# A change to a kernel

A Trainium2 kernel in raw Bass. Each change is traced through the code before it is run; then its result is given, and at the end why.

## The inputs

The reference program's inputs, by name, type and shape:

~~~text
dense_ctx: float32 [1024, 16]
ids: int32 [1024, 32]
tbl_0: float32 [1250, 64]
tbl_1: float32 [125000, 64]
tbl_2: float32 [1250, 64]
tbl_3: float32 [12500, 64]
tbl_4: float32 [12500, 64]
tbl_5: float32 [12500, 64]
tbl_6: float32 [1000, 64]
tbl_7: float32 [1250, 64]
tbl_8: float32 [125000, 64]
tbl_9: float32 [125000, 64]
tbl_10: float32 [1250, 64]
tbl_11: float32 [1000, 64]
tbl_12: float32 [1250, 64]
tbl_13: float32 [12500, 64]
tbl_14: float32 [1000, 64]
tbl_15: float32 [1250, 64]
tbl_16: float32 [1250, 64]
tbl_17: float32 [1000, 64]
tbl_18: float32 [12500, 64]
tbl_19: float32 [1000, 64]
tbl_20: float32 [1000, 64]
tbl_21: float32 [12500, 64]
tbl_22: float32 [1250, 64]
tbl_23: float32 [12500, 64]
tbl_24: float32 [1000, 64]
tbl_25: float32 [1250, 64]
tbl_26: float32 [1250, 64]
tbl_27: float32 [1000, 64]
tbl_28: float32 [1250, 64]
tbl_29: float32 [1250, 64]
tbl_30: float32 [1250, 64]
tbl_31: float32 [1250, 64]
W_top1: float32 [208, 512]
b_top1: float32 [512]
W_top2: float32 [512, 256]
b_top2: float32 [256]
W_top3: float32 [256, 1]
L0_rec_W0: float32 [128, 1024]
L0_rec_b0: float32 [128]
L0_rec_W1: float32 [128, 2048]
L0_rec_b1: float32 [128]
~~~

## The kernel

This version passes the check below.

~~~python
from contextlib import ExitStack
import concourse.bass as bass
from concourse import mybir
F32 = mybir.dt.float32
F32R = mybir.dt.float32r
I32 = mybir.dt.int32
ALU = mybir.AluOpType
ACT = mybir.ActivationFunctionType
AX = mybir.AxisListType
P = 128
B = 1024
F = 32
D = 64
O = 128
H = O // 2
DENSE = 16
H1, H2 = 512, 256
BC = B // P
DPC = 4
C = DPC * P
GPB = D // DPC
T = BC * GPB
SHIFTS = F // 2
SLOTS = [("L1", 0), ("L0", 0), ("L0", 1), ("L1", 1), ("L1", 2),
         ("L1", 3), ("L1", 4), ("L1", 5), ("L1", 6), ("L1", 7)]
NS = len(SLOTS)
LAG = 4
LOW_LAG = 2
NZ = 5
PLAIN = 12
LATE = 5
WHO_FIRST = "VNVNVNVNVN"
WHO = "VGGGVGGGVG"
SPREAD_FROM = PLAIN + 2
SPREAD_DMAS = 4
S_SQUARE = 1
S_STAGE = 3
S_STAGE_LOW = 2
S_TURN = 6
S_QUAD = 8
S_OUT1 = LAG - 1
S_L0_LAST = SLOTS.index(("L0", 1))
S_OUT0 = S_L0_LAST + LAG
def slots_of(t):
    if isinstance(t, int) and t < -1:
        return []
    if isinstance(t, int) and t < 0:
        return [s for s in range(NS) if SLOTS[s][0] == "L0"]
    if isinstance(t, int) and t == T - 1:
        return [s for s in range(NS) if SLOTS[s][0] == "L1"]
    return list(range(NS))
def who(t, s, first):
    return (WHO_FIRST if (t < PLAIN if isinstance(t, int) else first) else WHO)[s]
def spread(t, s, first):
    return s == 0 and (t >= SPREAD_FROM if isinstance(t, int) else not first)
def count(which, t, s, first):
    if isinstance(t, int):
        return sum(who(u, v, None) in which for u in range(-1, t + 1) for v in slots_of(u) if u < t or v <= s)
    t0 = 0 if first else PLAIN
    each = sum(w in which for w in (WHO_FIRST if first else WHO))
    return t * each + (count(which, t0, s, None) - t0 * each)
def cin_tower(nc, dense, ids, tables, w0, b0, w1, b1, wt1, bt1, wt2, bt2, wt3, x_rows, out):
    ctx = ExitStack()
    with ctx:
        def sb(name, shape, dt=F32):
            return ctx.enter_context(nc.sbuf_tensor(name, shape, dt))
        def ps(name, shape):
            return ctx.enter_context(nc.psum_tensor(name, shape, F32))
        def sem(name):
            return ctx.enter_context(nc.semaphore(name))
        emb = sb("emb", [P, BC * F, D])
        ids_sb = sb("ids_sb", [P, BC, F], I32)
        stage = sb("stage", [P, DPC, 2, 2, F], F32R)
        xhl0 = sb("xhl0", [P, C], F32R)
        xhl1 = sb("xhl1", [P, 2, C], F32R)
        x4 = sb("x4", [P, C])
        sq_r = sb("sq_r", [P, C], F32R)
        z = sb("z", [P, NZ, 2, C])
        z_hi = sb("z_hi", [P, NZ, 2, C], F32R)
        z_lo = sb("z_lo", [P, NZ, 2, C], F32R)
        hid2 = sb("hid2", [P, 2, C])
        direct = sb("direct", [P, C])
        rel1 = sb("rel1", [P, 2, C])
        acc0 = sb("acc0", [P, BC, C // 2])
        acc1 = sb("acc1", [P, BC, C // 2])
        ident = sb("ident", [P, P])
        ident_r = sb("ident_r", [P, P], F32R)
        sel_r = sb("sel_r", [P, F, H], F32R)
        rot_r = sb("rot_r", [P, SHIFTS, F], F32R)
        rep_r = sb("rep_r", [P, 4, F], F32R)
        w0_t = sb("w0_t", [P, SHIFTS // 4, O])
        w0_hi = sb("w0_hi", [P, SHIFTS // 4, O], F32R)
        w0_lo = sb("w0_lo", [P, SHIFTS // 4, O], F32R)
        w1_hi = sb("w1_hi", [P, F // 2, O], F32R)
        w1_lo = sb("w1_lo", [P, F // 2, O], F32R)
        w0_sq = sb("w0_sq", [P, O])
        w0_sq_r = sb("w0_sq_r", [P, O], F32R)
        w1_t = sb("w1_t", [P, F // 2, O])
        b0_sb = sb("b0_sb", [P, 1])
        b1_sb = sb("b1_sb", [P, 1])
        wt3_sb = sb("wt3_sb", [P, H2 // P])
        bt1_sb = sb("bt1_sb", [P, H1 // P])
        bt2_sb = sb("bt2_sb", [P, H2 // P])
        wt1a = sb("wt1a", [P, H1])
        scr = z[:, :, :, :].rearrange("p a b c -> p (a b c)")
        w0_sb, w0_sym = scr[:, 0:F * F], scr[:, F * F:2 * F * F]
        w0_pair = scr[:, 2 * F * F:2 * F * F + SHIFTS * F].rearrange("p (s i) -> p s i", i=F)
        w0_diag = scr[:, 3 * F * F:3 * F * F + P].rearrange("p (r i) -> p r i", i=F)
        fold = scr[:, 4 * F * F:4 * F * F + 2 * F]
        w1_sb = acc1[:, :, :].rearrange("p a b -> p (a b)")
        w1_mh = acc0[:, :, :].rearrange("p a b -> p (a b)")
        x_spread = w1_t[:, 0:2 * C // O, :].rearrange("p a b -> p (a b)").rearrange("p (a c) -> p a c", c=C)
        top = emb[:, :, :].rearrange("p a d -> p (a d)")
        feat_a, feat_b = top[:, 0:B], top[:, B:2 * B]
        h1_sb = top[:, 2 * B:2 * B + 4 * B].rearrange("p (k b) -> p k b", b=B)
        h2_sb = top[:, 6 * B:8 * B].rearrange("p (k b) -> p k b", b=B)
        y_sb = top[0:1, 8 * B:9 * B]
        odd_feat = top[:, 9 * B:10 * B]
        off = LATE * F * D
        wt1b = top[:, off:off + H1]
        off += H1
        wt2_sb = top[:, off:off + H1 // P * H2].rearrange("p (k n) -> p k n", n=H2)
        off += H1 // P * H2
        dense_sb = top[:, off:off + BC * DENSE].rearrange("p (c f) -> p c f", f=DENSE)
        pair = [ps(f"pair{i}", [P, 2, C]) for i in range(2)]
        p_out1 = ps("p_out1", [P, 2, C])
        p_out0 = ps("p_out0", [P, C])
        p_x = ps("p_x", [P, C])
        ids_loaded = sem("ids_loaded")
        w_loaded = sem("w_loaded")
        top_loaded = sem("top_loaded")
        gathered = [sem(f"gathered{i}") for i in range(BC)]
        emb_ready = sem("emb_ready")
        pool_made = sem("pool_made")
        ident_ready = sem("ident_ready")
        consts_ready = sem("consts_ready")
        w0_added = sem("w0_added")
        w0_folded = sem("w0_folded")
        w_turned = sem("w_turned")
        w_copied = sem("w_copied")
        acc_cleared = sem("acc_cleared")
        hi_staged = sem("hi_staged")
        w_split = sem("w_split")
        sq_ready = sem("sq_ready")
        zh_ready = sem("zh_ready")
        zl_vector = sem("zl_vector")
        zl_pool = sem("zl_pool")
        staged = sem("staged")
        transposed = sem("transposed")
        xhl0_ready = sem("xhl0_ready")
        xhl1_ready = sem("xhl1_ready")
        squared = sem("squared")
        quad_ready = sem("quad_ready")
        x4_ready = sem("x4_ready")
        x_rows_stored = sem("x_rows_stored")
        x_spread_loaded = sem("x_spread_loaded")
        selected = sem("selected")
        z_ready = sem("z_ready")
        contracted = sem("contracted")
        out0_ready = sem("out0_ready")
        hid_ready = sem("hid_ready")
        direct_ready = sem("direct_ready")
        direct_used = sem("direct_used")
        rel1_ready = sem("rel1_ready")
        rel1_used = sem("rel1_used")
        odd_summed = sem("odd_summed")
        dense_turned = sem("dense_turned")
        feat_cleared = sem("feat_cleared")
        feat_ready = sem("feat_ready")
        dense_ready = sem("dense_ready")
        top_mm = sem("top_mm")
        top_act = sem("top_act")
        stored = sem("stored")
        block = ctx.enter_context(nc.Block())
        def steps(eng, step):
            for t in (-2, -1, 0, 1):
                step(t)
            with eng.Fori(1, PLAIN // 2, 1) as i:
                step(2 * i, 0, True)
                step(2 * i + 1, 1, True)
            step(PLAIN)
            step(PLAIN + 1)
            with eng.Fori(PLAIN // 2 + 1, T // 2 - 1, 1) as i:
                step(2 * i, 0, False)
                step(2 * i + 1, 1, False)
            step(T - 2)
            step(T - 1)
        def has(t, k):
            return not isinstance(t, int) or 0 <= t + k < T
        BATCHES = [1, 4, 4, 4, 4, 4]
        TOP_ACTS = 2 * (H1 // P) + 2 * (H2 // P) + 2
        def turned(n):
            return pair[n % 2][:, 0, :]
        TOP_BANKS = [pair[0][:, 0, :], pair[0][:, 1, :], pair[1][:, 0, :], pair[1][:, 1, :]]
        def top_bank(n):
            return TOP_BANKS[n % 4]
        def pos(t, s):
            if isinstance(t, int):
                return count("NVG", t, s, None) - 1
            return t * NS + (pos(0, s))
        def at(t, p, s, n):
            return pos(t, s) % n if isinstance(t, int) else (p * NS + pos(0, s)) % n
        def lagged(t, p, first, n, lag):
            slots = slots_of(t)
            if n >= lag:
                return t, p, first, slots[n - lag]
            if isinstance(t, int) and t < 1:
                before = [(u, u % 2, None, s) for u in range(0, t) for s in slots_of(u)]
                k = len(before) - lag + n
                return before[k] if k >= 0 else None
            return t - 1, 1 - p, first, NS - lag + n
        def rest(t, lag):
            return [(t, t % 2, None, s) for s in slots_of(t)[-lag:]] if t in (-1, T - 1) else []
        W_LOADS = 4
        TOP_LOADS = 8
        def stage_low(eng, t):
            eng.wait_ge(hi_staged, t + 1)
            src = emb[:, bass.ds((t // GPB) * F, F), bass.ds((t % GPB) * DPC, DPC)].rearrange("p f d -> p d f")
            eng.tensor_tensor(stage[:, :, :, 1, :], src.unsqueeze(2).to_broadcast([P, DPC, 2, F]),
                              stage[:, :, :, 0, :], ALU.subtract).then_inc(staged, 1)
        @block.sync
        def _(sp):
            sp.dma_start(ids_sb[:, :, :], ids.rearrange("(c p) f -> p c f", p=P)).then_inc(ids_loaded, 16)
            sp.dma_start(w0_sb, w0).then_inc(w_loaded, 16)
            sp.dma_start(w1_sb, w1).then_inc(w_loaded, 16)
            sp.dma_start(b0_sb[:, :], b0.rearrange("(p a) -> p a", a=1)).then_inc(w_loaded, 16)
            sp.dma_start(b1_sb[:, :], b1.rearrange("(p a) -> p a", a=1)).then_inc(w_loaded, 16)
            sp.wait_ge(feat_cleared, 1)
            sp.dma_start(wt1a[0:DENSE, :], wt1[O + H:O + H + DENSE, :]).then_inc(top_loaded, 16)
            sp.dma_start(wt1a[H:P, :], wt1[0:H, :]).then_inc(top_loaded, 16)
            sp.dma_start(wt3_sb[:, :], wt3.rearrange("(k p) n -> p (k n)", p=P),
                         allow_slow_non_contiguous=True).then_inc(top_loaded, 16)
            sp.dma_start(bt1_sb[:, :], bt1.rearrange("(k p) -> p k", p=P),
                         allow_slow_non_contiguous=True).then_inc(top_loaded, 16)
            sp.dma_start(bt2_sb[:, :], bt2.rearrange("(k p) -> p k", p=P),
                         allow_slow_non_contiguous=True).then_inc(top_loaded, 16)
            def load_spread(t):
                n = t - SPREAD_FROM
                sp.wait_ge(x4_ready, t + 1)
                if not isinstance(t, int):
                    sp.wait_ge(x_spread_loaded, 16 * SPREAD_DMAS * n)
                sp.dma_start(x_rows, x4[0:4, :]).then_inc(x_rows_stored, 16)
                sp.wait_ge(x_rows_stored, 16 * (n + 1))
                if isinstance(t, int):
                    sp.wait_ge(contracted, pos(PLAIN - 1, NS - 1) + 1)
                else:
                    sp.wait_ge(z_ready, pos(t - 1, 0) + 1)
                for m in range(SPREAD_DMAS):
                    sp.dma_start(x_spread[(m % 2) * H:(m % 2 + 1) * H, m // 2, :],
                                 x_rows[m, :].partition_broadcast(H)).then_inc(x_spread_loaded, 16)
            load_spread(SPREAD_FROM)
            with sp.Fori(SPREAD_FROM + 1, T, 1) as t:
                load_spread(t)
            sp.wait_ge(staged, (LATE + 1) * GPB)
            sp.dma_start(wt1b[:, :], wt1[H:H + O, :]).then_inc(top_loaded, 16)
            sp.dma_start(wt2_sb[:, :, :], wt2.rearrange("(k p) n -> p k n", p=P)).then_inc(top_loaded, 16)
            sp.dma_start(dense_sb[:, :, :], dense.rearrange("(c p) f -> p c f", p=P)).then_inc(top_loaded, 16)
            sp.wait_ge(top_act, TOP_ACTS)
            sp.dma_start(out.rearrange("b a -> a b"), y_sb).then_inc(stored, 16)
            sp.wait_ge(stored, 16)
        @block.gpsimd
        def _(pool):
            def gather(c, fields):
                for f in fields:
                    pool.indirect_dma_start(
                        emb[:, c * F + f, :], None, tables[f],
                        bass.IndirectOffsetOnAxis(ap=ids_sb[:, c, f:f + 1], axis=0),
                    ).then_inc(gathered[c], 16)
            EARLY = 3
            made = [0]
            def after(ins):
                made[0] += 1
                ins.then_inc(pool_made, 1)
                pool.wait_ge(pool_made, made[0])
            after(pool.memset(ident[:, :], 0.0))
            pool.affine_select(out=ident[:, :], in_=ident[:, :], compare_op=ALU.not_equal, fill=1.0, base=0,
                               pattern=[[-1, P]], channel_multiplier=1).then_inc(ident_ready, 1)
            after(pool.memset(fold[:, :], 0.0))
            for base in range(F, -P, -F):
                after(pool.affine_select(out=fold[:, :], in_=fold[:, :], compare_op=ALU.not_equal, fill=1.0,
                                         base=base, pattern=[[-1, 2 * F]], channel_multiplier=1))
            pool.tensor_copy(fold[:, 0:1], fold[:, 0:1]).then_inc(ident_ready, 1)
            pool.wait_ge(ids_loaded, 16)
            gather(0, range(F))
            for c in range(BC):
                if c + 1 < BC:
                    gather(c + 1, range(EARLY))
                pool.wait_ge(gathered[c], 16 * F)
                pool.sem_inc(emb_ready, 1)
                if c + 1 < BC:
                    gather(c + 1, range(EARLY, F))
            def low_part(t, p, first, s):
                if who(t, s, first) != "G":
                    return
                pool.wait_ge(zh_ready, count("VG", t, s, first))
                buf = at(t, p, s, NZ)
                pool.tensor_tensor(z_lo[:, buf, :, :], z[:, buf, :, :], z_hi[:, buf, :, :],
                                   ALU.subtract).then_inc(zl_pool, 1)
            def step(t, p=None, first=None):
                p = t % 2 if p is None else p
                for s in range(NS):
                    if s in slots_of(t):
                        low_part(t, p, first, s)
                    if s == S_STAGE_LOW and has(t, 2):
                        stage_low(pool, t + 2)
            step(PLAIN)
            step(PLAIN + 1)
            with pool.Fori(PLAIN // 2 + 1, T // 2 - 1, 1) as i:
                step(2 * i, 0, False)
                step(2 * i + 1, 1, False)
            pool.wait_ge(staged, GPB)
            pool.memset(feat_a[:, :], 0.0).then_inc(feat_cleared, 1)
            step(T - 2)
            step(T - 1)
        @block.scalar
        def _(act):
            act.wait_ge(w_loaded, 16 * W_LOADS)
            for n in range(len(BATCHES)):
                act.wait_ge(w_turned, n + 1)
                width = BATCHES[n] * O
                if n == 0:
                    full, high = w0_sq[:, :], w0_sq_r[:, :]
                elif n == 1:
                    full, high = (w[:, :, :].rearrange("p a b -> p (a b)") for w in (w0_t, w0_hi))
                else:
                    full, high = (w[:, 4 * (n - 2):4 * (n - 1), :].rearrange("p a b -> p (a b)")
                                  for w in (w1_t, w1_hi))
                nc.scalar.copy(full, turned(n)[:, 0:width]).then_inc(w_copied, 1)
                nc.scalar.copy(high, turned(n)[:, 0:width]).then_inc(w_copied, 1)
            def stage_high(t):
                act.wait_ge(emb_ready, t // GPB + 1)
                if not isinstance(t, int) or t > 0:
                    act.wait_ge(transposed, t)
                src = emb[:, bass.ds((t // GPB) * F, F), bass.ds((t % GPB) * DPC, DPC)].rearrange("p f d -> p d f")
                nc.scalar.copy(stage[:, :, :, 0, :],
                               src.unsqueeze(2).to_broadcast([P, DPC, 2, F])).then_inc(hi_staged, 1)
            def copy_xhl0(t):
                act.wait_ge(transposed, t + 1)
                if not isinstance(t, int) or t > 0:
                    act.wait_ge(selected, pos(t - 2, S_L0_LAST) + 1)
                nc.scalar.copy(xhl0[:, :], p_x[:, :]).then_inc(xhl0_ready, 1)
            def copy_xhl1(t, p):
                act.wait_ge(xhl0_ready, t + 1)
                if not isinstance(t, int) or t > 1:
                    act.wait_ge(selected, pos(t - 2, NS - 1) + 1)
                nc.scalar.copy(xhl1[:, p, :], xhl0[:, :]).then_inc(xhl1_ready, 1)
            def copy_x4(t, first):
                act.wait_ge(quad_ready, t + 1)
                if not isinstance(t, int) or t > 0:
                    act.wait_ge(z_ready, pos(t - 2, S_L0_LAST) + 1)
                if spread(t - 1, 0, first):
                    act.wait_ge(x_rows_stored, 16 * (t - SPREAD_FROM))
                nc.scalar.copy(x4[:, :], p_x[:, :]).then_inc(x4_ready, 1)
                act.wait_ge(x4_ready, t + 1)
                nc.scalar.activation(p_x[:, :], p_x[:, :], ACT.Square).then_inc(squared, 1)
            def square_high(t):
                act.wait_ge(squared, 2 * t + 1)
                if not isinstance(t, int) or t > 0:
                    act.wait_ge(out0_ready, t)
                nc.scalar.copy(sq_r[:, :], p_x[:, :]).then_inc(squared, 1)
            def relu_out0(t, p):
                act.wait_ge(out0_ready, t + 1)
                if not isinstance(t, int) or t > 1:
                    act.wait_ge(z_ready, pos(t - 2, NS - 1) + 1)
                nc.scalar.activation(hid2[0:H, p, :], p_out0[0:H, :], ACT.Relu,
                                     bias=b0_sb[0:H, :]).then_inc(hid_ready, 1)
                nc.scalar.activation(hid2[H:P, p, :], p_out0[0:H, :], ACT.Relu,
                                     bias=b0_sb[0:H, :]).then_inc(hid_ready, 1)
            def relu_direct(t, p):
                if not isinstance(t, int) or t > 1:
                    act.wait_ge(direct_used, t - p)
                rows = slice(0, H) if p else slice(H, P)
                nc.scalar.activation(direct[rows, :], p_out0[H:P, :], ACT.Relu,
                                     bias=b0_sb[H:P, :]).then_inc(direct_ready, 1)
            def relu_out1(t, p):
                act.wait_ge(contracted, pos(t, NS - 1) + 1)
                if not isinstance(t, int) or t > 1:
                    act.wait_ge(rel1_used, 2 * (t - 1))
                nc.scalar.activation(rel1[:, p, :], p_out1[:, p, :], ACT.Relu,
                                     bias=b1_sb[:, :]).then_inc(rel1_ready, 1)
            def high_part(t, p, first, s):
                if who(t, s, first) == "N":
                    return
                act.wait_ge(z_ready, pos(t, s) + 1)
                if not isinstance(t, int) or pos(t, s) >= NZ:
                    act.wait_ge(contracted, pos(t, s) + 1 - NZ)
                buf = at(t, p, s, NZ)
                nc.scalar.copy(z_hi[:, buf, :, :], z[:, buf, :, :]).then_inc(zh_ready, 1)
            def step(t, p=None, first=None):
                p = t % 2 if p is None else p
                for s in range(NS):
                    if s in slots_of(t):
                        high_part(t, p, first, s)
                    if s == 0 and has(t, 0):
                        relu_direct(t, p)
                    if s == S_SQUARE and has(t, 1):
                        square_high(t + 1)
                    if s == 2 and has(t, 1):
                        copy_xhl1(t + 1, 1 - p)
                    if s == S_STAGE and has(t, 2):
                        stage_high(t + 2)
                    if s == S_OUT1 and has(t, -1):
                        relu_out1(t - 1, 1 - p)
                    if s == S_TURN and has(t, 2):
                        copy_xhl0(t + 2)
                    if s == S_OUT0 + 1 and has(t, 1):
                        relu_out0(t + 1, 1 - p)
                    if s == S_QUAD + 1 and has(t, 2):
                        copy_x4(t + 2, first)
            steps(act, step)
            relu_out1(T - 1, (T - 1) % 2)
            done = 0
            act.wait_ge(top_loaded, 16 * TOP_LOADS)
            act.wait_ge(feat_cleared, 2)
            for half in range(2):
                act.wait_ge(dense_turned, half + 1)
                nc.scalar.copy(feat_a[0:DENSE, half * C:(half + 1) * C],
                               p_out0[0:DENSE, :] if half == 0 else p_x[0:DENSE, :]).then_inc(dense_ready, 1)
            for half in range(2):
                cols = slice(half * C, (half + 1) * C)
                for k in range(H1 // P):
                    done += 1
                    act.wait_ge(top_mm, done)
                    nc.scalar.activation(h1_sb[:, k, cols], top_bank(done - 1), ACT.Relu,
                                         bias=bt1_sb[:, k:k + 1]).then_inc(top_act, 1)
            for half in range(2):
                cols = slice(half * C, (half + 1) * C)
                for k in range(H2 // P):
                    done += 1
                    act.wait_ge(top_mm, done)
                    nc.scalar.activation(h2_sb[:, k, cols], top_bank(done - 1), ACT.Relu,
                                         bias=bt2_sb[:, k:k + 1]).then_inc(top_act, 1)
            for half in range(2):
                done += 1
                act.wait_ge(top_mm, done)
                nc.scalar.copy(y_sb[:, half * C:(half + 1) * C],
                               top_bank(done - 1)[0:1, :]).then_inc(top_act, 1)
        EARLIER, LAST = slice(0, BC - 1), slice(BC - 1, BC)
        @block.vector
        def _(dve):
            nc.vector.memset(wt1a[:, :], 0.0).then_inc(feat_cleared, 1)
            dve.wait_ge(ident_ready, 2)
            nc.vector.tensor_copy(ident_r[:, :], ident[:, :])
            nc.vector.tensor_copy(sel_r[:, :, :], fold[:, 0:F].unsqueeze(2).to_broadcast([P, F, H]))
            for s in range(SHIFTS):
                nc.vector.tensor_copy(rot_r[:, s, :], fold[:, s + 1:s + 1 + F])
            nc.vector.tensor_copy(rep_r[:, :, :],
                                  fold[:, 0:F].unsqueeze(1).to_broadcast([P, 4, F])).then_inc(consts_ready, 1)
            dve.wait_ge(w_loaded, 16 * W_LOADS)
            v = w0_sb.rearrange("p (i j) -> p i j", j=F)
            nc.vector.tensor_tensor(w0_sym.rearrange("p (i j) -> p i j", j=F), v,
                                    w0_sb.rearrange("p (i j) -> p j i", j=F), ALU.add).then_inc(w0_added, 1)
            nc.vector.tensor_copy(w1_mh.rearrange("p (m h) -> p m h", h=H),
                                  w1_sb.rearrange("p (h m) -> p m h", m=F))
            for r in range(4):
                nc.vector.tensor_scalar(w0_diag[:, r, :], w0_sb[:, 0:F * F:F + 1], 1.0, None, ALU.mult)
            dve.wait_ge(w0_added, 1)
            for s in range(1, SHIFTS + 1):
                scale = 0.5 if s == SHIFTS else 1.0
                split = F - s
                nc.vector.tensor_scalar(w0_pair[:, s - 1, 0:split], w0_sym[:, s:s + (F + 1) * (split - 1) + 1:F + 1],
                                        scale, None, ALU.mult)
                start = (F + 1) * split + s - F
                last = nc.vector.tensor_scalar(w0_pair[:, s - 1, split:F],
                                               w0_sym[:, start:start + (F + 1) * (s - 1) + 1:F + 1],
                                               scale, None, ALU.mult)
            last.then_inc(w0_folded, 1)
            for n in range(len(BATCHES)):
                dve.wait_ge(w_copied, 2 * (n + 1))
                if n == 0:
                    for q in (1, 3):
                        rows = slice(q * F, (q + 1) * F)
                        last = nc.vector.tensor_tensor(w0_sq_r[rows, :], w0_sq[rows, :], w0_sq_r[rows, :],
                                                       ALU.subtract)
                elif n == 1:
                    last = nc.vector.tensor_tensor(w0_lo[:, :, :], w0_t[:, :, :], w0_hi[:, :, :], ALU.subtract)
                else:
                    k = slice(4 * (n - 2), 4 * (n - 1))
                    last = nc.vector.tensor_tensor(w1_lo[:, k, :], w1_t[:, k, :], w1_hi[:, k, :], ALU.subtract)
                last.then_inc(w_split, 1)
            def squares_low(t):
                dve.wait_ge(squared, 2 * (t + 1))
                nc.vector.tensor_tensor(sq_r[H:P, :], p_x[H:P, :], sq_r[H:P, :], ALU.subtract).then_inc(sq_ready, 1)
            def multiply(t, p, first, s, other):
                g = pos(t, s)
                if spread(t, s, first):
                    rows = x_spread
                    dve.wait_ge(x_spread_loaded, 16 * SPREAD_DMAS * (t - SPREAD_FROM + 1))
                else:
                    rows = pair[at(t, p, s, 2)]
                    dve.wait_ge(selected, g + 1)
                if not isinstance(t, int) or g >= NZ:
                    dve.wait_ge(contracted, g + 1 - NZ)
                nc.vector.tensor_tensor(z[:, at(t, p, s, NZ), :, :], rows[:, :, :],
                                        other.unsqueeze(1).to_broadcast([P, 2, C]),
                                        ALU.mult).then_inc(z_ready, 1)
            def low_part(entry, a):
                if entry is None or who(entry[0], entry[3], entry[2]) != "V":
                    return
                t, p, first, s = entry
                dve.wait_ge(zh_ready, count("VG", t, s, first))
                buf = at(t, p, s, NZ)
                nc.vector.tensor_tensor(z_lo[:, buf, a, :], z[:, buf, a, :], z_hi[:, buf, a, :],
                                        ALU.subtract).then_inc(zl_vector, 1)
            def add_up(t, before, acc, src, used):
                for half in range(2):
                    if half or not isinstance(t, int) or before > 0:
                        dve.wait_ge(used, before + half)
                    dst = acc[:, bass.ds(t // GPB, 1), :]
                    nc.vector.tensor_tensor(dst, dst, src[:, half * (C // 2):(half + 1) * (C // 2)].unsqueeze(1),
                                            ALU.add).then_inc(used, 1)
            def add_direct(t):
                dve.wait_ge(direct_ready, t + 1)
                add_up(t, t - 1, acc0, direct, direct_used)
            def add_rel1(t, p):
                dve.wait_ge(rel1_ready, t + 1)
                add_up(t, 2 * t, acc1, rel1[:, p, :], rel1_used)
            def dim_sums(dst, acc, groups):
                return nc.vector.tensor_reduce(dst[:, groups.start * P:groups.stop * P].rearrange("p (c b) -> p c b", b=P),
                                               acc[:, groups, :].rearrange("p c (d b) -> p c b d", b=P),
                                               AX.X, ALU.add)
            def even_sums(groups, chunks):
                dve.wait_ge(feat_cleared, 2)
                dve.wait_ge(direct_used, chunks)
                dim_sums(feat_a[H:P, :], acc0[H:P, :, :], groups)
            def odd_sums(groups):
                dim_sums(odd_feat[H:P, :], acc0[0:H, :, :], groups).then_inc(odd_summed, 1)
            def both_sums(groups, n):
                dve.wait_ge(odd_summed, n)
                cols = slice(groups.start * P, groups.stop * P)
                nc.vector.tensor_tensor(feat_a[H:P, cols], feat_a[H:P, cols], odd_feat[H:P, cols],
                                        ALU.add).then_inc(feat_ready, 1)
            def rel1_sums(groups, chunks):
                dve.wait_ge(rel1_used, 2 * chunks)
                dim_sums(feat_b, acc1, groups).then_inc(feat_ready, 1)
            dve.wait_ge(w_turned, len(BATCHES))
            nc.vector.memset(acc0[:, :, :], 0.0).then_inc(acc_cleared, 1)
            nc.vector.memset(acc1[:, :, :], 0.0).then_inc(acc_cleared, 1)
            dve.wait_ge(acc_cleared, 2)
            def step(t, p=None, first=None):
                p = t % 2 if p is None else p
                slots = slots_of(t)
                for s in range(NS):
                    if s in slots:
                        kind, k = SLOTS[s]
                        if (kind, k) == ("L1", 0):
                            dve.wait_ge(hid_ready, 2 * (t + 1))
                        if (kind, k) == ("L0", 0):
                            dve.wait_ge(x4_ready, t + 2)
                        multiply(t, p, first, s, x4[:, :] if kind == "L0" else hid2[:, p, :])
                        for a in (1, 0):
                            low_part(lagged(t, p, first, slots.index(s), LOW_LAG + a), a)
                    if s == S_SQUARE + 3 and has(t, 1):
                        squares_low(t + 1)
                    if s == S_STAGE + 2 and has(t, 2) and (t < PLAIN if isinstance(t, int) else first):
                        stage_low(dve, t + 2)
                    if isinstance(t, int) and (t, s) == (T - 2, 1):
                        even_sums(EARLIER, T - GPB)
                    if isinstance(t, int) and (t, s) == (T - 2, 5):
                        odd_sums(EARLIER)
                    if isinstance(t, int) and (t, s) == (T - 2, 9):
                        both_sums(EARLIER, 1)
                    if isinstance(t, int) and (t, s) == (T - 1, 5):
                        rel1_sums(EARLIER, T - GPB)
                    if s == 8 and p == 1 and has(t, 0):
                        add_direct(t)
                    if s == 7 and has(t, -1):
                        add_rel1(t - 1, 1 - p)
                if isinstance(t, int):
                    left = rest(t, LOW_LAG + 1)
                    for i, entry in enumerate(left):
                        for a in range(2):
                            if a == 1 or len(left) <= LOW_LAG or i > 0:
                                low_part(entry, a)
            steps(dve, step)
            even_sums(LAST, T)
            odd_sums(LAST)
            both_sums(LAST, 2)
            add_rel1(T - 1, (T - 1) % 2)
            rel1_sums(LAST, T)
        @block.tensor
        def _(pe):
            pe.wait_ge(ident_ready, 1)
            pe.wait_ge(w0_folded, 1)
            for n, batch in enumerate(BATCHES):
                if n >= 2:
                    pe.wait_ge(w_copied, 2 * (n - 1))
                for a in range(batch):
                    if n == 0:
                        src = w0_diag.rearrange("p r i -> p (r i)")
                    elif n == 1:
                        src = w0_pair[:, 4 * a:4 * a + 4, :].rearrange("p s i -> p (s i)")
                    else:
                        j = 4 * (n - 2) + a
                        src = w1_mh[:, j * P:(j + 1) * P]
                    last = nc.tensor.transpose(turned(n)[:, a * O:(a + 1) * O], src, ident[:, :])
                last.then_inc(w_turned, 1)
            pe.wait_ge(w_copied, 2 * len(BATCHES))
            pe.wait_ge(w_split, len(BATCHES))
            pe.wait_ge(consts_ready, 1)
            def transpose_chunk(t):
                pe.wait_ge(staged, t + 1)
                if not isinstance(t, int) or t > 0:
                    pe.wait_ge(sq_ready, t)
                for d in range(DPC):
                    last = nc.tensor.matmul(p_x[:, d * P:(d + 1) * P], stage[:, d, :, :, :].rearrange("p c l f -> p (c l f)"), ident_r[:, :],
                                            start=True, stop=True)
                last.then_inc(transposed, 1)
            def quadruple(t):
                pe.wait_ge(xhl0_ready, t + 1)
                nc.tensor.matmul(p_x[:, :], rep_r[0:2 * F, :, :].rearrange("p r i -> p (r i)"), xhl0[0:2 * F, :],
                                 start=True, stop=True).then_inc(quad_ready, 1)
            def select(t, p, first, s):
                kind, k = SLOTS[s]
                g = pos(t, s)
                x = xhl1[:, p, :] if kind == "L1" else xhl0[:, :]
                if spread(t, s, first):
                    return
                if (kind, k) == ("L1", 1 if spread(t, 0, first) else 0):
                    pe.wait_ge(xhl1_ready, t + 1)
                if not isinstance(t, int) or g >= 2:
                    pe.wait_ge(z_ready, g - 1)
                for a in range(2):
                    rows = slice(a * 2 * F, (a + 1) * 2 * F)
                    j = 2 * k + a
                    pick = (sel_r[rows, 2 * j:2 * j + 2, :] if kind == "L1" else rot_r[rows, 4 * j:4 * j + 4, :]
                            ).rearrange("p a b -> p (a b)")
                    last = nc.tensor.matmul(pair[at(t, p, s, 2)][:, a, :], pick, x[rows, :],
                                            start=True, stop=True)
                after_spread = slots_of(t).index(s) == 1 and spread(t, 0, first)
                last.then_inc(selected, 2 if after_spread else 1)
            def squares(t):
                pe.wait_ge(sq_ready, t + 1)
                nc.tensor.matmul(p_out0[:, :], w0_sq_r[:, :], sq_r[:, :], start=False,
                                 stop=True).then_inc(out0_ready, 1)
            def contract(entry):
                if entry is None:
                    return
                t, p, first, s = entry
                kind, k = SLOTS[s]
                if (kind, k) == ("L0", 0) and (not isinstance(t, int) or t >= 0):
                    pe.wait_ge(direct_ready, t + 1)
                if (kind, k) == ("L1", 0) and (not isinstance(t, int) or t > 1):
                    pe.wait_ge(rel1_ready, t - 1)
                maker = who(t, s, first)
                if maker == "N":
                    pe.wait_ge(z_ready, pos(t, s) + 1)
                else:
                    pe.wait_ge(zh_ready, count("VG", t, s, first))
                buf = at(t, p, s, NZ)
                full, high, low = (w1_t, w1_hi, w1_lo) if kind == "L1" else (w0_t, w0_hi, w0_lo)
                dst = p_out1[:, p, :] if kind == "L1" else p_out0[:, :]
                tiles = F // 2 if kind == "L1" else SHIFTS // 4
                work = []
                for a in range(2):
                    j = 2 * k + a
                    if maker == "N":
                        work.append((full[:, j, :], z[:, buf, a, :], a, False))
                    else:
                        work += [(w[:, j, :], z_hi[:, buf, a, :], a, False) for w in (high, low)]
                if maker != "N":
                    work += [(high[:, 2 * k + a, :], z_lo[:, buf, a, :], a, True) for a in range(2)]
                for i, (w, x, a, x_low) in enumerate(work):
                    if maker == "V" and x_low:
                        pe.wait_ge(zl_vector, 2 * count("V", t, s, first) - 1 + a)
                    if maker == "G" and x_low and a == 0:
                        pe.wait_ge(zl_pool, count("G", t, s, first))
                    last = nc.tensor.matmul(dst, w, x, start=(k == 0 and i == 0),
                                            stop=(kind == "L1" and 2 * k + 2 == tiles and i == len(work) - 1))
                last.then_inc(contracted, 1)
                if (kind, k) == ("L0", 1):
                    squares(t + 1)
            def step(t, p=None, first=None):
                p = t % 2 if p is None else p
                slots = slots_of(t)
                for s in range(NS):
                    if s in slots:
                        select(t, p, first, s)
                        contract(lagged(t, p, first, slots.index(s), LAG))
                    if s == S_TURN and has(t, 2):
                        transpose_chunk(t + 2)
                    if s == S_QUAD and has(t, 2):
                        quadruple(t + 2)
                for entry in rest(t, LAG) if isinstance(t, int) else []:
                    contract(entry)
            steps(pe, step)
            pe.wait_ge(top_loaded, 16 * TOP_LOADS)
            pe.wait_ge(direct_ready, T)
            pe.wait_ge(sq_ready, T)
            for c in range(BC):
                bank = p_out0 if c < 4 else p_x
                last = nc.tensor.transpose(bank[0:DENSE, (c % 4) * P:(c % 4 + 1) * P], dense_sb[:, c, :], ident[:, :])
                if c % 4 == 3:
                    last.then_inc(dense_turned, 1)
            done = 0
            for half in range(2):
                pe.wait_ge(feat_ready, 2 + 2 * half)
                pe.wait_ge(dense_ready, half + 1)
                cols = slice(half * C, (half + 1) * C)
                for k in range(H1 // P):
                    if done >= 4:
                        pe.wait_ge(top_act, done - 3)
                    nc.tensor.matmul(top_bank(done), wt1a[:, k * P:(k + 1) * P], feat_a[:, cols], start=True, stop=False)
                    nc.tensor.matmul(top_bank(done), wt1b[:, k * P:(k + 1) * P], feat_b[:, cols], start=False,
                                     stop=True).then_inc(top_mm, 1)
                    done += 1
            for half in range(2):
                cols = slice(half * C, (half + 1) * C)
                for k in range(H2 // P):
                    pe.wait_ge(top_act, max(done - 3, 4 * (half + 1)))
                    for q in range(H1 // P):
                        last = nc.tensor.matmul(top_bank(done), wt2_sb[:, q, k * P:(k + 1) * P], h1_sb[:, q, cols],
                                                start=(q == 0), stop=(q == H1 // P - 1))
                    last.then_inc(top_mm, 1)
                    done += 1
            for half in range(2):
                cols = slice(half * C, (half + 1) * C)
                pe.wait_ge(top_act, max(done - 3, 8 + 2 * (half + 1)))
                for q in range(H2 // P):
                    last = nc.tensor.matmul(top_bank(done)[0:1, :], wt3_sb[:, q:q + 1], h2_sb[:, q, cols],
                                            start=(q == 0), stop=(q == H2 // P - 1))
                last.then_inc(top_mm, 1)
                done += 1
_FIRST = ["dense_ctx", "ids"]
_TABLES = [f"tbl_{i}" for i in range(F)]
_REST = ["L0_rec_W0", "L0_rec_b0", "L0_rec_W1", "L0_rec_b1", "W_top1", "b_top1", "W_top2", "b_top2", "W_top3"]
def kernel(**inputs):
    import numpy as np
    import concourse.bacc as bacc
    from concourse.bass_utils import run_bass_kernel_spmd
    nc = bacc.Bacc("TRN2", target_bir_lowering=False, num_devices=1)
    arrays, aps = {}, {}
    for name in _FIRST + _TABLES + _REST:
        a = np.ascontiguousarray(inputs[name])
        arrays[f"in_{name}"] = a
        aps[name] = nc.dram_tensor(f"in_{name}", a.shape, mybir.dt.from_np(a.dtype), kind="ExternalInput").ap()
    x_rows = nc.dram_tensor("x_rows", (4, C), F32, kind="Internal").ap()
    out = nc.dram_tensor("out_y", (B, 1), F32, kind="ExternalOutput").ap()
    cin_tower(nc, aps["dense_ctx"], aps["ids"], [aps[n] for n in _TABLES], *[aps[n] for n in _REST], x_rows, out)
    return run_bass_kernel_spmd(nc, [arrays], core_ids=[0]).results[0]["out_y"]
~~~

## The check

Each version is built for the chip and then run in the instruction-level simulator with its race detector on. The run must end, and the outputs must be finite and agree with the reference within bounds. A version can fail by a data race, a semaphore race, a deadlock, NaN or inf, wrong values, a read of memory that it has not written, or a refusal by the build. The simulator fills memory that was never written with NaN and refuses most reads of bytes that still belong to an earlier tile.

## Change 1, to the kernel above

~~~diff
--- before.py
+++ after.py
@@ -31,8 +31,10 @@
 LATE = 5
 WHO_FIRST = "VNVNVNVNVN"
 WHO = "VGGGVGGGVG"
+SPREAD = (SLOTS.index(("L1", 0)), SLOTS.index(("L1", 1)))
 SPREAD_FROM = PLAIN + 2
 SPREAD_DMAS = 4
+ROWS_SPREAD = len(SPREAD) * SPREAD_DMAS
 S_SQUARE = 1
 S_STAGE = 3
 S_STAGE_LOW = 2
@@ -52,7 +54,7 @@
 def who(t, s, first):
     return (WHO_FIRST if (t < PLAIN if isinstance(t, int) else first) else WHO)[s]
 def spread(t, s, first):
-    return s == 0 and (t >= SPREAD_FROM if isinstance(t, int) else not first)
+    return s in SPREAD and (t >= SPREAD_FROM if isinstance(t, int) else not first)
 def count(which, t, s, first):
     if isinstance(t, int):
         return sum(who(u, v, None) in which for u in range(-1, t + 1) for v in slots_of(u) if u < t or v <= s)
@@ -109,7 +111,8 @@
         fold = scr[:, 4 * F * F:4 * F * F + 2 * F]
         w1_sb = acc1[:, :, :].rearrange("p a b -> p (a b)")
         w1_mh = acc0[:, :, :].rearrange("p a b -> p (a b)")
-        x_spread = w1_t[:, 0:2 * C // O, :].rearrange("p a b -> p (a b)").rearrange("p (a c) -> p a c", c=C)
+        x_spread = w1_t[:, 0:2 * len(SPREAD) * C // O, :].rearrange("p a b -> p (a b)").rearrange(
+            "p (n a c) -> p n a c", c=C, a=2)
         top = emb[:, :, :].rearrange("p a d -> p (a d)")
         feat_a, feat_b = top[:, 0:B], top[:, B:2 * B]
         h1_sb = top[:, 2 * B:2 * B + 4 * B].rearrange("p (k b) -> p k b", b=B)
@@ -153,7 +156,7 @@
         quad_ready = sem("quad_ready")
         x4_ready = sem("x4_ready")
         x_rows_stored = sem("x_rows_stored")
-        x_spread_loaded = sem("x_spread_loaded")
+        x_spread_loaded = [sem(f"x_spread_loaded{i}") for i in range(len(SPREAD))]
         selected = sem("selected")
         z_ready = sem("z_ready")
         contracted = sem("contracted")
@@ -238,16 +241,18 @@
                 n = t - SPREAD_FROM
                 sp.wait_ge(x4_ready, t + 1)
                 if not isinstance(t, int):
-                    sp.wait_ge(x_spread_loaded, 16 * SPREAD_DMAS * n)
-                sp.dma_start(x_rows, x4[0:4, :]).then_inc(x_rows_stored, 16)
+                    sp.wait_ge(x_spread_loaded[-1], 16 * SPREAD_DMAS * n)
+                sp.dma_start(x_rows, x4[0:ROWS_SPREAD, :]).then_inc(x_rows_stored, 16)
                 sp.wait_ge(x_rows_stored, 16 * (n + 1))
                 if isinstance(t, int):
                     sp.wait_ge(contracted, pos(PLAIN - 1, NS - 1) + 1)
-                else:
-                    sp.wait_ge(z_ready, pos(t - 1, 0) + 1)
-                for m in range(SPREAD_DMAS):
-                    sp.dma_start(x_spread[(m % 2) * H:(m % 2 + 1) * H, m // 2, :],
-                                 x_rows[m, :].partition_broadcast(H)).then_inc(x_spread_loaded, 16)
+                for i, s in enumerate(SPREAD):
+                    if not isinstance(t, int):
+                        sp.wait_ge(z_ready, pos(t - 1, s) + 1)
+                    for m in range(SPREAD_DMAS):
+                        sp.dma_start(x_spread[(m % 2) * H:(m % 2 + 1) * H, i, m // 2, :],
+                                     x_rows[i * SPREAD_DMAS + m, :].partition_broadcast(H)
+                                     ).then_inc(x_spread_loaded[i], 16)
             load_spread(SPREAD_FROM)
             with sp.Fori(SPREAD_FROM + 1, T, 1) as t:
                 load_spread(t)
@@ -484,8 +489,8 @@
             def multiply(t, p, first, s, other):
                 g = pos(t, s)
                 if spread(t, s, first):
-                    rows = x_spread
-                    dve.wait_ge(x_spread_loaded, 16 * SPREAD_DMAS * (t - SPREAD_FROM + 1))
+                    rows = x_spread[:, SPREAD.index(s), :, :]
+                    dve.wait_ge(x_spread_loaded[SPREAD.index(s)], 16 * SPREAD_DMAS * (t - SPREAD_FROM + 1))
                 else:
                     rows = pair[at(t, p, s, 2)]
                     dve.wait_ge(selected, g + 1)
@@ -564,7 +569,7 @@
                         rel1_sums(EARLIER, T - GPB)
                     if s == 8 and p == 1 and has(t, 0):
                         add_direct(t)
-                    if s == 7 and has(t, -1):
+                    if s == 6 and has(t, -1):
                         add_rel1(t - 1, 1 - p)
                 if isinstance(t, int):
                     left = rest(t, LOW_LAG + 1)
@@ -616,7 +621,7 @@
                 x = xhl1[:, p, :] if kind == "L1" else xhl0[:, :]
                 if spread(t, s, first):
                     return
-                if (kind, k) == ("L1", 1 if spread(t, 0, first) else 0):
+                if (kind, k) == ("L1", len(SPREAD) if spread(t, 0, first) else 0):
                     pe.wait_ge(xhl1_ready, t + 1)
                 if not isinstance(t, int) or g >= 2:
                     pe.wait_ge(z_ready, g - 1)
@@ -627,8 +632,12 @@
                             ).rearrange("p a b -> p (a b)")
                     last = nc.tensor.matmul(pair[at(t, p, s, 2)][:, a, :], pick, x[rows, :],
                                             start=True, stop=True)
-                after_spread = slots_of(t).index(s) == 1 and spread(t, 0, first)
-                last.then_inc(selected, 2 if after_spread else 1)
+                steps_up = 1
+                for before in reversed(slots_of(t)[:slots_of(t).index(s)]):
+                    if not spread(t, before, first):
+                        break
+                    steps_up += 1
+                last.then_inc(selected, steps_up)
             def squares(t):
                 pe.wait_ge(sq_ready, t + 1)
                 nc.tensor.matmul(p_out0[:, :], w0_sq_r[:, :], sq_r[:, :], start=False,
@@ -734,7 +743,7 @@
         a = np.ascontiguousarray(inputs[name])
         arrays[f"in_{name}"] = a
         aps[name] = nc.dram_tensor(f"in_{name}", a.shape, mybir.dt.from_np(a.dtype), kind="ExternalInput").ap()
-    x_rows = nc.dram_tensor("x_rows", (4, C), F32, kind="Internal").ap()
+    x_rows = nc.dram_tensor("x_rows", (ROWS_SPREAD, C), F32, kind="Internal").ap()
     out = nc.dram_tensor("out_y", (B, 1), F32, kind="ExternalOutput").ap()
     cin_tower(nc, aps["dense_ctx"], aps["ids"], [aps[n] for n in _TABLES], *[aps[n] for n in _REST], x_rows, out)
     return run_bass_kernel_spmd(nc, [arrays], core_ids=[0]).results[0]["out_y"]
~~~

### Trace

1. The diff, in order.
 - New constants: `SPREAD = (0, 3)`, `ROWS_SPREAD = 8`.
 - `spread` is now true for slots 0 and 3 from step 14.
 - `x_spread` grows from 8 tiles of `w1_t` to 16, viewed as [P, 2, 2, C].
 - `x_spread_loaded` becomes two semaphores.
 - `load_spread` stores 8 rows of `x4`, waits, of the load semaphores, on `x_spread_loaded[-1]` only, and issues two groups of four loads, each group behind its own `z_ready` wait.
 - `multiply` picks the view and semaphore by slot.
 - `add_rel1` moves from s == 7 to s == 6.
 - The `xhl1_ready` wait moves to ("L1", 2).
 - `selected` rises by `steps_up`.
 - DRAM `x_rows` becomes (8, C).

2. Shapes. `2 * 2 * 512 // 128` = 16 tiles, and `w1_t` has `F // 2` = 16, so the slice fits exactly. 16*128 = 2048 = n(2)*a(2)*c(512). Each load fills [64, 512] from a broadcast row, and `rows[:, :, :]` is [P, 2, C]. SBUF does not grow. The multiply still reads SBUF operands starting at partition 0.

3. Are the values right? `rep_r[0:64]` sums the high and low rows of each field, so rows 0..7 of `x4` hold fields 0..7. ("L1", 1) has j = 2, 3 and selects fields 4, 5, 6, 7. Group i = 1 reads rows 4+m into half `m % 2`, plane `m // 2`: plane 0 gets 4 and 5, plane 1 gets 6 and 7. The values match.

4. Does anything still need the upper half of `w1_t`? Only maker "N" reads `w1_t` in `contract`, and `WHO` holds no N. The first load waits `contracted >= pos(PLAIN - 1, NS - 1) + 1`, which covers every N contraction. The splitting reads on the vector engine precede the `w_split` wait before any contraction. The overlay closes.

5. `selected`, by hand. In step 14, s = 1 finds slot 0 spread and adds 2. s = 2 adds 1. s = 3 returns. s = 4 finds slot 3 spread, then slot 2 not, and adds 2. s = 5..9 add 1 each: 2+1+2+5 = 10 = NS. In step 127 the slots are [0, 3, 4, ...], so s = 4 finds both 3 and 0 and adds 3, and the other five add 1: 8 in all. The waits `pos(t - 2, S_L0_LAST) + 1` and `pos(t - 2, NS - 1) + 1` land on real matmuls. The banks stay safe, because select s = 4 waits `z_ready >= g - 1`, which includes the multiply of s = 2.

6. `xhl1_ready`: slots 0 and 3 are not selected in a spread step, so ("L1", 2) at s = 4 is the first reader of `xhl1`. `len(SPREAD)` = 2 names it, in step 127 too. Closed.

7. Does `add_rel1` at s == 6 deadlock? It needs `relu_out1(t-1)`, which the scalar queue issues at s = 3 and which waits for contraction (t-1, 9). PE performs that at slot index 3. In step 127 that index is s = 5, whose select needs only the multiply of s = 3. The vector queue has passed that before s = 6. The scalar queue's next high parts are behind `relu_out1`, but nothing the vector queue does through s = 5 needs the high part of (127, 4). The `rel1_used` counts and order do not change. No cycle.

8. Does the load chain deadlock? The store of item t+1 needs `x4_ready >= t + 2`, made in step t-1, and group 1 of item t, which waits for multiply (t-1, 3). That multiply needs group 1 of item t-1. `copy_x4(t+2)` needs the store of t+1. All dependencies point backward.

9. Is the new semaphore pair sound? Multiply (t, 0) waits for 64*(n+1) on semaphore 0, and item t+1's group 0 is issued after `z_ready >= pos(t, 0) + 1`, after that multiply. Group 1 is gated likewise by `pos(t, 3) + 1`. No increment of a later item can help an earlier wait, and neither destination half is overwritten under its reader.

10. Is DRAM `x_rows` protected against the next store? Item 14 issues group 0, which reads rows 0..3 with increments on `x_spread_loaded[0]`, then group 1, which reads rows 4..7 with increments on `[1]`. For item 15 the queue runs `sp.wait_ge(x4_ready, 16)`, then `sp.wait_ge(x_spread_loaded[-1], 64)`, then `sp.dma_start(x_rows, x4[0:ROWS_SPREAD, :])`, which overwrites rows 0..7. Nothing here awaits `[0] >= 64`. Before the change the single count 64*n covered all four loads.

11. Can another chain supply it? The only waiter on `[0]` is multiply (14, 0), seen by others as `z_ready >= pos(14, 0) + 1`. `x4_ready >= 16` comes from `copy_x4(15)` in scalar step 13, which has seen `z_ready` up to (13, 9), `quad_ready`, and `x_rows_stored >= 16`; none includes multiply (14, 0). Group 1 of item 15 and its `z_ready` waits come after the store. At item 60 the same holds: the store of 60 is free once group 1 of 59 has landed and x4 of 60 is ready, while (59, 0) may not have run. No wait on group 0's own semaphore orders its reads before the store.

12. Does group 1's completion stand in for group 0's? The Trainium skill's DMA page says completion is not FIFO per issuing engine, and that the ordering an author has is the completion semaphore. It also says that within one queue of one SDMA engine a later descriptor's completion guarantees that the earlier one finished reading. All eight loads have a [64, 512] shape, so k is 16 for each if the patterns go out unchanged; on the chip the reads of group 0 may therefore be over. That is a silicon property depending on how transfers divide, not a semaphore edge. A detector that follows semaphores sees a read and a write of rows 0..3 unordered; one that credits queue order sees none. The printed lines do not say which applies.

13. The other `x4` edge: the store reads rows 0..7, and `copy_x4(t)` waits `x_rows_stored >= 16 * (t - 14)`, which covers the whole store. The loads wait `16 * (n + 1)`. Both close.

14. Weighing. Values, counts, banks and progress all close. The remaining fault is the dropped completion of group 0 before `x_rows` is rewritten, first possible at item 15. It yields a data race in DRAM if only semaphores order DMAs. Correct values are likely in practice, because group 0 is issued well before. The forecast is a data race, held with moderate confidence because same-queue read order might be credited.

Verdict before the run: it fails with a data race (chance of passing: 45 in 100).

### Result

The version passed the check.

## Why change 1 passed

A near version deadlocked:

~~~text
DeadlockException: Deadlock detected!
simulate(): machine quiescent with 22 timeline(s) still parked — deadlock:
  The program has branches, so an instruction said to be still to come may never run.
  Core 0: DVE is stuck at I-2801 (EventSemaphore, just before kernel.py:499): selected (Sem136) is 1279 and must be >= 1280. Everything found on this core that adds to it has run; PE I-4254 (Matmult, kernel.py:633) is the last
~~~

From that version to this one:

~~~diff
--- before.py
+++ after.py
@@ -570,5 +570,5 @@
                     if s == 8 and p == 1 and has(t, 0):
                         add_direct(t)
-                    if s == 7 and has(t, -1):
+                    if s == 6 and has(t, -1):
                         add_rel1(t - 1, 1 - p)
                 if isinstance(t, int):
@@ -633,7 +633,10 @@
                     last = nc.tensor.matmul(pair[at(t, p, s, 2)][:, a, :], pick, x[rows, :],
                                             start=True, stop=True)
-                before = slots_of(t).index(s) - 1
-                after_spread = before >= 0 and spread(t, slots_of(t)[before], first)
-                last.then_inc(selected, 2 if after_spread else 1)
+                steps_up = 1
+                for before in reversed(slots_of(t)[:slots_of(t).index(s)]):
+                    if not spread(t, before, first):
+                        break
+                    steps_up += 1
+                last.then_inc(selected, steps_up)
             def squares(t):
                 pe.wait_ge(sq_ready, t + 1)
~~~

The place most easily broken is the running total of `selected` in step 127. There `slots_of` leaves slots 0, 3, 4, ..., 9, and both 0 and 3 are spread, so `select` returns for both. The select of slot 4 must add 3, one for itself and two for the skipped slots. The loop `for before in reversed(slots_of(t)[:slots_of(t).index(s)])` counts both.

The near version looked back only one slot and added 2. Steps -1 to 126 contribute 2 + 127*10 = 1272. Slot 4 then gives 1274, and slots 5 to 9 give 1279. The final multiply waits `selected` >= `g + 1` = 1280, exactly the message's 1279 against 1280 with every adder run. The multiplies of slots 4 to 8 in that step would each have been met one select late, and those of slots 0 and 3 do not wait on `selected`, so only the last hangs. The rule comes from the code: `multiply` waits on a position that counts skipped slots.

The other risk is the rewrite of `x_rows`. Of the load semaphores, the store waits only on `x_spread_loaded[-1]`. The Trainium skill's DMA page says that on one queue of one engine a later completion guarantees that earlier descriptors finished reading. All eight loads have outer size 64, so k is likely 16 for each, and group 1's full count covers group 0's reads. The run reports no race there; which rule the detector applies is not shown.

On a chip. No chip run of this version is shown, and a pass in the simulator leaves that open.

The trace in hindsight. Step 14 went wrong, on ground left open in step 12. Step 12 cited the rule that a later descriptor's completion means the earlier one "finished reading", and found k = 16 for all eight loads. Step 14 then let the missing semaphore edge decide for a race: "It yields a data race in DRAM if only semaphores order DMAs." That condition was assumed.

The hazard is a write after reads, and finished reading is all it needs. The loads use `x_spread[(m % 2) * H:(m % 2 + 1) * H, i, m // 2, :]` and `partition_broadcast(H)`, with outer size 64 on both sides, all issued by `sp`. That could have closed it before the run, subject to the patterns going out unchanged.

Steps 10 and 11 are right that no wait on group 0's own semaphore comes before the store. The passing version still has no such wait. Step 5's counts are right, including the 3 in step 127.

To carry over. When skipped producers are made up by a larger increment, recount the total in the peeled last step, where removed slots can put two skipped ones side by side. When a wait on earlier DMA loads is dropped before their source is overwritten, check whether a later full count on the same queue and the same engines already implies that their reads are finished.
